# A change to a kernel

A Trainium2 kernel in raw Bass. Each change is traced through the code before it is run; then its result is given, and at the end why.

## The inputs

From the reference program:

~~~python
kernel_name = 'mk_seq_preln_d1_jaxref_r4_c3c013'
~~~

The reference program's inputs, by name, type and shape:

~~~text
L0_attn_x: float32 [4, 2048, 512]
L0_attn_time_maa_k: float32 [1, 1, 512]
L0_attn_time_maa_v: float32 [1, 1, 512]
L0_attn_time_maa_r: float32 [1, 1, 512]
L0_attn_time_maa_g: float32 [1, 1, 512]
L0_attn_time_decay: float32 [32, 1]
L0_attn_time_faaaa: float32 [32, 1]
L0_attn_Wr: float32 [512, 512]
L0_attn_Wk: float32 [512, 512]
L0_attn_Wv: float32 [512, 512]
L0_attn_Wg: float32 [512, 512]
L0_attn_Wo: float32 [512, 512]
L0_attn_gamma: float32 [512]
L0_attn_beta: float32 [512]
L0_ffn_W0: float32 [2048, 512]
L0_ffn_bias0: float32 [2048]
L0_ffn_W1: float32 [512, 2048]
L0_ffn_bias1: float32 [512]
~~~

## The kernel

This version passes the check below. Parts that the changes do not touch are left out, as marked.

~~~python
from contextlib import ExitStack
import numpy as np
import concourse.bass as bass
from concourse import mybir
F32, F16, I32, U16 = mybir.dt.float32, mybir.dt.float16, mybir.dt.int32, mybir.dt.uint16
ALU = mybir.AluOpType
ACT = mybir.ActivationFunctionType
AX = mybir.AxisListType
P = 128
C = 512
H, N = 32, 16
G = C // P
HID = 2048
Q = 64
BT, NT = 256, 2
# ... lines 16 to 31 left out
def rsqrt_step(eng, k, done, at, x, y, t):
# ... lines 33 to 36 left out
    elif k == 1:
        op = eng.tensor_scalar(y.bitcast(I32), t.bitcast(I32), -1.0, float(RSQRT_MAGIC), ALU.mult, ALU.add)
    elif k % 3 == 2:
        op = eng.tensor_tensor(t, y, y, ALU.mult)
    elif k % 3 == 0:
# ... lines 42 to 46 left out
STACK_PER = 16 * 3
STEADY = 3
# ... lines 49 to 55 stand in the diff
SQRT_BIAS = 0x1FC00000
POW2_PER = 7
def piece(n, place):
    return PIECES * n + PREPARED_AT[n].index(place) if n < 2 and place in PREPARED_AT[n] else None
def rows(t):
    return slice(P * t, P * t + P)
def by_head(ap):
    return ap.rearrange("p (h d) -> p h d", h=H)
def program(nc, ctx, a, consts, x, out, wd, nb):
    def sb(name, shape, dt=F32, own=ctx):
        return own.enter_context(nc.sbuf_tensor(name, shape, dt))
    def ps(name, shape, dt=F32):
        return ctx.enter_context(nc.psum_tensor(name, shape, dt))
    def sem(name):
        return ctx.enter_context(nc.semaphore(name))
# ... lines 71 to 76 left out
    ident = sb("ident", [P, P])
    WT = sb("WT", [P, 5, 2, G, C], F16)
    rho = sb("rho", [P, 5])
# ... lines 80 to 109 left out
    mix = sb("mix", [P, 2, 2, G, BT], F16)
    B = ps("B", [P, C])
    YT = ps("YT", [P, 3, C])
    Y = YT[:, 0:2, :]
    T32 = YT[:, 2, :]
    s_ident, s_const, s_maa, s_tin, s_b = (sem(f"s_{v}") for v in ("ident", "const", "maa", "tin", "b"))
    s_xa, s_st, s_kx, s_rx = (sem(f"s_{v}") for v in ("xa", "st", "kx", "rx"))
    s_raw = [sem(f"s_raw{t}") for t in range(PIECES)]
    s_stash = [sem(f"s_stash{t}") for t in range(PIECES)]
    s_psq, s_pm, s_pall, s_pscl, s_ptr, s_phi, s_plo = (
        sem(f"s_{v}") for v in ("psq", "pm", "pall", "pscl", "ptr", "phi", "plo"))
    s_ones = sem("s_ones")
    s_xr = [sem(f"s_xr{t}") for t in range(2)]
    s_vbd = [sem(f"s_vbd{t}") for t in range(NT)]
    s_w = [sem(f"s_w{t}") for t in range(RING)]
    s_e0, s_n, s_x, s_t = (sem(f"s_{v}") for v in ("e0", "n", "x", "t"))
    s_bn, s_va, s_rs, s_mean, s_xn, s_X, s_xT, s_carry, s_dx, s_mix, s_mh, s_ml = (
        sem(f"s_{v}") for v in ("bn", "va", "rs", "mean", "xn", "X", "xT", "carry", "dx", "mix", "mh", "ml"))
    s_xw, s_xwT = sem("s_xw"), sem("s_xwT")
    s_yw, s_ywT = sem("s_yw"), sem("s_ywT")
    s_pK, s_pR, s_pG, s_pV, s_kh, s_kl, s_rh, s_rl = (
        sem(f"s_{v}") for v in ("pK", "pR", "pG", "pV", "kh", "kl", "rh", "rl"))
    s_vh, s_vl, s_vw, s_vwh, s_vwl, s_kN, s_tg, s_gT = (
        sem(f"s_{v}") for v in ("vh", "vl", "vw", "vwh", "vwl", "kN", "tg", "gT"))
    s_sc, s_am, s_ah, s_al, s_av, s_in, s_kv, s_km, s_S, s_wsf, s_Sh, s_Sl, s_yi, s_y = (
        sem(f"s_{v}") for v in ("sc", "am", "ah", "al", "av", "in", "kv", "km", "S", "wsf", "Sh", "Sl", "yi", "y"))
    s_ylo = sem("s_ylo")
    s_sq, s_gs, s_gn, s_yn, s_yT, s_af, s_yg, s_ygh, s_ygl, s_Wo, s_x1, s_zero = (
        sem(f"s_{v}") for v in ("sq", "gs", "gn", "yn", "yT", "af", "yg", "ygh", "ygl", "Wo", "x1", "zero"))
    s_fbn, s_xh, s_fx, s_up, s_h, s_dn, s_e, s_o = (
        sem(f"s_{v}") for v in ("fbn", "xh", "fx", "up", "h", "dn", "e", "o"))
# ... lines 141 to 153 left out
    def of_rows(first, last):
        return slice(int(first > ROWS), 1 + int(last == LATER))
# ... lines 156 to 161 left out
        at = of_rows(first, last)
# ... lines 163 to 166 left out
    def dve_power_half(eng, n, k):
# ... lines 168 to 172 left out
        at = slice(EDGES[first], EDGES[last + 1])
        rsqrt_step(eng, k, s_rs, powers(n), rs_a[:, at], rs_r[:, at], rs_t[:, at])
    def dve_last_powers(eng, kind):
# ... lines 176 to 179 left out
        at = slice(EDGES[kind], EDGES[kind + 1])
# ... lines 181 to 183 left out
        at = of_rows(*has(n))
        eng.wait_ge(s_rs, powers(n) + RSQRT_STEPS)
        eng.scalar_tensor_tensor(out=rs_n[:, at, :], in0=mv[:, at, :, 0], scalar=-1.0,
                                 in1=rs_r[:, :].rearrange("p (k c) -> p k c", k=2)[:, at, 0:NT],
                                 op0=ALU.mult, op1=ALU.mult).then_inc(s_mean, 1)
    def dve_dx(eng, n):
        eng.wait_ge(s_xT, NT * (n + 1))
        eng.wait_ge(s_carry, n + 1)
        eng.tensor_tensor(dx[:, :, :], xnT[:, :, 0:BT], xnT[:, :, 1:BT + 1], ALU.subtract).then_inc(s_dx, 1)
# ... lines 193 to 208 left out
    def act_xT(eng, n):
# ... lines 210 to 213 left out
        for t in range(NT):
            eng.wait_ge(s_X, NT * n + t + 1)
            src = T32 if t else B[:, :]
            eng.activation(xnT[:, :, 1 + P * t:1 + P * t + P], src.rearrange("p (g t) -> p g t", g=G),
                           ACT.Copy).then_inc(s_xT, 1)
# ... lines 219 to 230 left out
    def act_x_join(eng, n):
# ... lines 232 to 235 left out
        src = x_wordsT.rearrange("p (h t g k) -> p h g t k", h=2, t=NT, g=G)
        dst = halves(xnT[:, :, 1:BT + 1]).rearrange("p g (t k) h -> p h g t k", t=NT)
        for h in range(2):
            eng.activation(dst[:, h], src[:, h], ACT.Copy).then_inc(s_xT, 1)
    def act_mix_hi(eng, n, m):
# ... lines 241 to 243 left out
        elif due(2 * n):
            eng.wait_ge((s_pV, s_pG)[m], 2 * n)
        eng.activation(mix[:, m % 2, 0, :, :], mixf[:, m % 2, :, :], ACT.Copy).then_inc(s_mh, 1)
    def mix_lo(eng, n, m):
        eng.wait_ge(s_mh, 4 * n + m + 1)
        eng.tensor_tensor(mix[:, m % 2, 1, :, :], mixf[:, m % 2, :, :], mix[:, m % 2, 0, :, :],
                          ALU.subtract).then_inc(s_ml, 1)
    def pe_X(eng, n, t):
        eng.wait_ge(s_xn, NT * n + t + 1)
        dst = T32 if t else B
        for g in range(G):
            tr = eng.transpose(dst[:, rows(g)], xa[:, t, rows(g)], ident[:, :])
        tr.then_inc(s_X, 1)
# ... lines 257 to 274 left out
    def act_piece_square(eng, n, j, squares):
        q = PIECES * n + j
        eng.wait_ge(s_raw[j], 16 * (n + 1))
        if due(q):
            eng.wait_ge(s_psq, q)
        eng.activation(squares, raw_piece(j), ACT.Square, accum_out=f_sum[:, q:q + 1]).then_inc(s_psq, 1)
    def dve_power(eng, k, done, at, most, root, scale):
        if k > 0:
            eng.wait_ge(done, at + k)
        if k == 0:
            op = eng.tensor_scalar(root, most, 1e-24, None, ALU.max)
        elif k == 1:
            op = eng.tensor_scalar(root.bitcast(I32), root.bitcast(I32), 1, None, ALU.logical_shift_right)
        elif k == 2:
            op = eng.tensor_scalar(root.bitcast(I32), root.bitcast(I32), 1.0, float(SQRT_BIAS), ALU.mult, ALU.add)
        elif k == 3:
            op = eng.tensor_scalar(root.bitcast(I32), root.bitcast(I32), EXP_BITS, None, ALU.bitwise_and)
        elif k == 4:
            op = eng.reciprocal(scale, root)
        elif k == 5:
            op = eng.tensor_scalar(scale, scale, KS, None, ALU.mult)
# ... lines 296 to 308 stand in the diff
        mine = tabs[:, 3 * Q + 2:3 * Q + 10]
        ep = sb("ep", [P, NT * 8], F32, own)
        up = sb("up", [P, NT * 8], F32, own)
        un = sb("un", [P, H], F32, own)
        en = sb("en", [P, H], F32, own)
        en_mine = sb("en_mine", [P, G, 8], F32, own)
# ... lines 315 to 325 stand in the diff
            return 16 * G if u in (K_, R_) else 16
        def load(eng, u):
            if u in (K_, R_):
                source = weights[u].rearrange("(b q e) c -> b e q c", b=G, q=4)
                for b in range(G):
                    eng.dma_start(raw[:, u, b, :], source[b]).then_inc(landed[u], 16)
            else:
                eng.dma_start(raw[:, u, :, :], weights[u].rearrange("(b p) c -> p b c", p=P)).then_inc(landed[u], 16)
        def act_square(eng, u):
            eng.wait_ge(landed[u], full(u))
            if due(ORDER.index(u)):
# ... lines 337 to 356 stand in the diff
                eng.activation(WT[:, u, 0, 2 * half:2 * half + 2, :], tp[at % 3], ACT.Identity,
                               scale=scl[:, u:u + 1]).then_inc(s_hi, 1)
# ... lines 359 to 368 stand in the diff
                eng.activation(wmask[:, q, :], dist, ACT.Exp, scale=ep[:, q:q + 1]).then_inc(s_x, 1)
        def act_fades(eng):
# ... lines 371 to 374 left out
        def dve_ep(eng):
            eng.wait_ge(s_e0, 1)
            for p in range(2):
                half = slice(Q * p, Q * p + Q)
                eng.tensor_scalar(ep[half, :], en[half, p:H:2], -1.0, None, ALU.mult).then_inc(s_ep, 1)
        def dve_exponents(eng):
            eng.wait_ge(s_tab, 48)
            eng.tensor_scalar(wb[:, :], en[:, :], ages[:, 0:1], None, ALU.mult).then_inc(s_n, 1)
            eng.tensor_scalar(wk[:, :], en[:, :], ages[:, 1:2], None, ALU.mult).then_inc(s_n, 1)
            for p in range(2):
                half = slice(Q * p, Q * p + Q)
# ... lines 386 to 396 left out
        def dve_tables_rest(eng):
# ... lines 398 to 406 left out
            eng.memset(flag[:, :], 1.0).then_inc(s_t, 1)
            eng.wait_ge(s_t, 7)
# ... lines 409 to 414 stand in the diff
            eng.wait_ge(s_t, 10)
            eng.reciprocal(gn_eps[:, :], gn_eps[:, :]).then_inc(s_t, 1)
# ... lines 417 to 420 left out
            eng.tensor_scalar(half_rho_g[:, :], rho[:, G_:G_ + 1], 0.5 / KS, None, ALU.mult).then_inc(s_t, 1)
            eng.tensor_tensor(out_scale[:, :], rho[:, G_:G_ + 1], rho[:, O_:O_ + 1], ALU.mult).then_inc(s_t, 1)
# ... lines 423 to 425 left out
        with nc.Block() as block:
            @block.sync
            def _(eng):
                eng.dma_start(xa[:, :, :], x_rows(x, 0)).then_inc(s_xa, 16)
                eng.dma_start(ident[:, :], consts["ident"]).then_inc(s_ident, 16)
                load(eng, K_)
# ... lines 432 to 434 left out
                load(eng, R_)
                eng.dma_start(centring[:, :], consts["centring"]).then_inc(s_const, 16)
                for u in (V_, G_, O_):
# ... lines 438 to 443 left out
                              allow_slow_non_contiguous=True).then_inc(s_b, 16)
                eng.dma_start(b1[:, :], a["L0_ffn_bias1"].partition_broadcast(P)).then_inc(s_b, 16)
# ... lines 446 to 471 stand in the diff
                eng.dma_start(tabs[:, :], consts["tabs"]).then_inc(s_tab, 16)
                eng.dma_start(un[:, :], bonus.rearrange("h o -> (h o)").partition_broadcast(P)).then_inc(s_tab, 16)
# ... lines 474 to 478 left out
                eng.wait_ge(s_tab, 48)
                eng.activation(en[:, :], en[:, :], ACT.Exp).then_inc(s_e0, 1)
                act_exps(eng, 0)
                act_square(eng, K_)
                act_norm(eng, 0)
                act_exps(eng, 1)
                act_xT(eng, 0)
                act_hi(eng, K_)
# ... lines 487 to 507 stand in the diff
                    dve_stats(eng, 0, t)
                dve_ep(eng)
                for t in range(NT):
                    dve_mean_var(eng, 0, t)
                dve_row_var(eng, -1)
                for k in range(RSQRT_STEPS):
                    dve_power_half(eng, -1, k)
# ... lines 515 to 538 stand in the diff
    rT = sb("rT", [P, 2, G, BT], F16)
    kx = sb("kx", [P, 4, G, BT], F16)
    rx = sb("rx", [P, 4, G, BT], F16)
# ... lines 542 to 550 left out
    S = sb("S", [P, C])
# ... lines 552 to 558 left out
    f_bn = sb("f_bn", [P, NT, 6])
    xh = sb("xh", [P, NT, C], F16)
    xT = sb("xT", [P, NT, G, P], F16)
    e16 = sb("e16", [P, NT, C], F16)
    sc = ps("sc", [P, 2, C])
    F = ps("F", [P, 2, C])
    x_words = att32[:, :, :].rearrange("p a c -> p (a c)").bitcast(U16)
    x_wordsT = att[:, 0, :, :].rearrange("p a c -> p (a c)").bitcast(U16)
    y_words = ygT[:, :, :].rearrange("p g t -> p (g t)").bitcast(U16)
    y_wordsT = y[:, :, :].rearrange("p t c -> p (t c)").bitcast(U16)
    def gate_at(n, half):
# ... lines 570 to 576 left out
    def pe_piece_mean(eng, k):
        eng.wait_ge(s_ones, 1)
        eng.wait_ge(s_kl, 2 * k + 2)
        if k == 0:
            eng.wait_ge(s_psq, PIECES)
            sums = f_sum[:, 0:PIECES]
        else:
            eng.wait_ge(s_pm, 1)
            sums = f_most[:, :]
        eng.matmul(piece_mean[:, 0:1] if k else piece_mean, mean_of, sums, start=True, stop=True).then_inc(s_pall, 1)
    def dve_piece_most(eng):
        eng.wait_ge(s_psq, 2 * PIECES)
        eng.tensor_reduce(f_most[:, :], f_sum[:, PIECES:2 * PIECES], AX.X, ALU.max).then_inc(s_pm, 1)
    def dve_piece_scale(eng, k):
        eng.wait_ge(s_pall, k + 1)
        at = slice(PIECES, PIECES + 1) if k else slice(0, PIECES)
        most = piece_mean[:, 0:1] if k else piece_mean
        for i in range(POW2_PER):
            dve_power(eng, i, s_pscl, POW2_PER * k, most, f_rho[:, at], f_scl[:, at])
    def piece_scale(q):
        k = q // PIECES
        at = q if q < PIECES else PIECES
        return f_scl[:, at:at + 1], POW2_PER * k + POW2_PER - 1
    def pe_prepare(eng, n, place):
        q = piece(n, place)
        if q is None:
            return
        j = q % PIECES
# ... lines 605 to 610 stand in the diff
                    src = raw_piece(j)[:, C * i + P * b:C * i + P * b + P]
                else:
                    src = raw_piece(j)[:, 2 * P * b + P * i:2 * P * b + P * i + P]
                tr = eng.transpose(F[:, i, rows(b)], src, ident[:, :])
        tr.then_inc(s_ptr, 1)
    def act_prepare(eng, n, place):
# ... lines 617 to 623 left out
        eng.activation(parts_of(q % PIECES)[:, :, 0:C], F[:, :, :], ACT.Identity, scale=scale).then_inc(s_phi, 1)
    def dve_prepare(eng, n, place):
# ... lines 626 to 632 left out
        eng.scalar_tensor_tensor(out=parts[:, :, C:2 * C], in0=F[:, :, :], scalar=scale, in1=parts[:, :, 0:C],
                                 op0=ALU.mult, op1=ALU.subtract).then_inc(s_plo, 1)
# ... lines 635 to 638 left out
    def pe_project_T(eng, out, w, n, m, half):
        for gg in range(2):
            g = 2 * half + gg
            for i, (a, b) in enumerate(PASSES):
                for kk in range(G):
                    mm = eng.matmul(out[:, gg * BT:(gg + 1) * BT], WT[:, w, a, kk, rows(g)],
# ... lines 645 to 649 left out
    def pe_K(eng, n, half):
        if due(n):
            eng.wait_ge(s_am, 8 * (n - 1) + 7 + half)
        pe_project_T(eng, sc[:, half, :], K_, n, 0, half).then_inc(s_pK, 1)
    def pe_R(eng, n, half):
        if half == 0:
            if due(n - 1):
                eng.wait_ge(s_x1, NT * (n - 1))
            pe_project_T(eng, B, R_, n, 1, 0).then_inc(s_pR, 1)
        else:
            if due(NT * n):
                eng.wait_ge(s_y, NT * n)
            pe_project_T(eng, T32, R_, n, 1, 1).then_inc(s_pR, 1)
# ... lines 663 to 668 stand in the diff
                                start=(i == 0 and kk == 0), stop=(i == 2 and kk == G - 1))
        mm.then_inc(s_pV, 1)
    def pe_yT(eng, n):
# ... lines 672 to 676 left out
        if n == 1:
            eng.wait_ge(s_pscl, POW2_PER + 1)
        for t in range(NT):
            eng.wait_ge(s_yn, NT * p + t + 1)
            for g in range(G):
                tr = eng.transpose(sc[:, t, rows(g)], y[:, t, rows(g)], ident[:, :])
            tr.then_inc(s_yT, 1)
    def pe_scores(eng, n, c):
# ... lines 685 to 691 left out
        for x in range(2):
            if c:
                eng.wait_ge(s_am, 8 * n + 2 * (c - 1) + x + 1)
            for gg in range(2):
                g = 2 * x + gg
                for q in range(4):
                    for p in range(2):
                        head = slice(Q * p, Q * p + Q)
# ... lines 700 to 724 left out
    def pe_from_state(eng, n, t):
# ... lines 726 to 730 left out
        for g in range(G):
            for i, (a, b) in enumerate(PASSES):
                for cc in range(2):
                    at = P * t + Q * cc
                    mm = eng.matmul(Y[Q * cc:Q * cc + Q, 1, rows(g)], rT[:, a, g, at:at + Q],
                                    Shl[:, cc, b, rows(g)], start=(i == 0), stop=(i == 2))
                    if g == G - 1 and i == 2:
                        mm.then_inc(s_in, 1)
    def pe_kv(eng, n, t, ahead):
        if t == 0:
            if ahead:
                eng.wait_ge(s_xT, NT * (n + 2))
# ... lines 743 to 751 left out
        for g in range(G):
            for i, (a, b) in enumerate(PASSES):
                for cc in range(2):
                    part = slice(Q * cc, Q * cc + Q)
                    dst = Y[:, 1, rows(g)] if cc else T32[:, rows(g)]
                    mm = eng.matmul(dst, kN[part, a, g, t, :], vw[part, t, b, rows(g)],
# ... lines 758 to 760 left out
    def pe_G(eng, n, half, ahead):
        if half == 0:
            pe_mixed(eng, n, 3)
            eng.wait_ge(s_rl, 2 * n + 1)
            if ahead:
                eng.wait_ge(s_xT, NT * (n + 1) + 1)
        else:
            eng.wait_ge(s_gT, 2 * n + 1)
        pe_project_T(eng, B, G_, n, 3, half).then_inc(s_pG, 1)
    def pe_Wo(eng, n, t):
# ... lines 771 to 779 left out
        for i, (a, b) in enumerate(PASSES):
            for kk in range(G):
                mm = eng.matmul(B[:, :], yg[:, a, kk, rows(t)], WT[:, O_, b, kk, :],
                                start=(i == 0 and kk == 0), stop=(i == 2 and kk == G - 1))
        mm.then_inc(s_Wo, 1)
    def up_place(f, j):
        return Y[:, j % 2, :] if f >= nb - 2 else F[:, j % 2, :]
    def pe_up(eng, n, j):
        f = n - 2
        use = UNITS * f + j
        eng.wait_ge(s_w[use % RING], 16 * (use // RING + 1))
        if j == 0:
            eng.wait_ge(s_fx, 16 * (f + 1))
        if j >= 2:
            eng.wait_ge(s_h, NH * f + 2 * (j - 2) + 2)
        elif f == nb - 2:
            eng.wait_ge(s_y, NT * nb)
        elif f == nb - 1:
            eng.wait_ge(s_h, NH * f)
        elif due(f):
            eng.wait_ge(s_e, NT * (f - 1) + j + 1)
        else:
            eng.wait_ge(s_plo, 2 * PIECES)
        for i in range(2):
            for a in range(2):
                for kk in range(G):
                    mm = eng.matmul(up_place(f, j)[:, i * BT:(i + 1) * BT],
                                    ring[:, use % RING, i, a * C + kk * P:a * C + (kk + 1) * P], xT[:, :, kk, :],
                                    start=(kk == 0 and a == 0), stop=(kk == G - 1 and a == 1))
        mm.then_inc(s_up, 1)
    LAST_PARTS = ((0, 0, C, 2), (1, 0, C // 2, 1), (1, C // 2, C // 2, 1))
    def last_place(t, at, width):
        return sc[:, 0, 0:width] if at else F[:, t, at:at + width]
    def pe_last_down(eng):
        f = nb - 1
        eng.wait_ge(s_h, NH * nb)
        for t, at, width, count in LAST_PARTS:
            for j in range(4, 8):
# ... lines 818 to 820 left out
                for i in range(2):
                    k = 2 * j + i
                    for a in range(2):
                        mm = eng.matmul(last_place(t, at, width), hT[:, k, rows(t)],
# ... lines 825 to 827 left out
    def pe_down_of_last(eng, j):
        f = nb - 1
        use = UNITS * f + 8 + j
        eng.wait_ge(s_w[use % RING], 16 * (use // RING + 1))
        eng.wait_ge(s_h, NH * f + 2 * j + 2)
        for i in range(2):
            k = 2 * j + i
            for t, at, width, _ in LAST_PARTS:
# ... lines 836 to 839 left out
                for a in range(2):
                    mm = eng.matmul(last_place(t, at, width), hT[:, k, rows(t)],
# ... lines 842 to 844 left out
    def pe_down(eng, f, j):
# ... lines 846 to 848 left out
        use = UNITS * f + 8 + j
# ... lines 850 to 852 left out
        for i in range(2):
            k = 2 * j + i
            for t in range(NT):
                if k == 0 and f == nb - 2:
                    eng.wait_ge(s_e, NT * (f - 1) + t + 1)
                elif k == 0:
                    eng.wait_ge(s_h, NH * (f + 1) - 2 * (NT - 1 - t))
                for a in range(2):
                    mm = eng.matmul(F[:, t, :], hT[:, k, rows(t)], ring[:, use % RING, i, a * C:(a + 1) * C],
                                    start=(k == 0 and a == 0), stop=(k == NH - 1 and a == 1))
        mm.then_inc(s_dn, 1)
    def pe_next_X(eng, n):
        eng.wait_ge(s_rl, 2 * n + 1)
        pe_X(eng, n + 1, 0)
        eng.wait_ge(s_rl, 2 * n + 2)
        pe_X(eng, n + 1, 1)
    def pe_after_attention(eng, n):
        for j in range(4, 8):
            pe_down(eng, n - 3, j)
# ... lines 872 to 880 stand in the diff
    def pe_step(eng, n):
        att_n, tail, ff, ahead, late = in_step(n)
# ... lines 883 to 891 left out
        if late:
# ... lines 893 to 895 left out
        if late:
# ... lines 897 to 900 left out
        if late:
            pe_down(eng, n - 3, 6)
        if att_n:
            pe_R(eng, n, 1)
            pe_prepare(eng, n, "R1")
# ... lines 906 to 917 stand in the diff
        if att_n:
            pe_V(eng, n, 1)
            pe_prepare(eng, n, "V1")
        if ff:
            pe_up(eng, n, 1)
        if tail and not y_by_dma(n - 1):
            pe_yT(eng, n)
        if ff:
            pe_up(eng, n, 2)
        if att_n:
            pe_prepare(eng, n, "X1")
        if ff:
            pe_up(eng, n, 3)
# ... lines 931 to 935 left out
        if ff:
            pe_up(eng, n, 4)
# ... lines 938 to 940 left out
        if ff:
            pe_up(eng, n, 5)
# ... lines 943 to 945 left out
        if ff:
            pe_up(eng, n, 6)
# ... lines 948 to 952 left out
        if ff:
            pe_up(eng, n, 7)
# ... lines 955 to 958 left out
        if ff:
# ... lines 960 to 963 left out
        if ff:
# ... lines 965 to 967 left out
        if ff:
# ... lines 969 to 972 left out
        if ff:
            pe_down(eng, n - 2, 3)
    def dve_lo(eng, projected, dst, half):
        g2 = slice(2 * half, 2 * half + 2)
        return eng.scalar_tensor_tensor(out=dst[:, 1, g2, :], in0=projected.rearrange("p (g t) -> p g t", g=2),
                                        scalar=1.0 / KS, in1=dst[:, 0, g2, :], op0=ALU.mult, op1=ALU.subtract)
    def dve_K_lo(eng, n, half):
        eng.wait_ge(s_kh, 2 * n + half + 1)
        dve_lo(eng, sc[:, half, :], kT, half).then_inc(s_kl, 1)
    def dve_R_lo(eng, n, half):
        eng.wait_ge(s_rh, 2 * n + half + 1)
        dve_lo(eng, T32 if half else B[:, :], rT, half).then_inc(s_rl, 1)
# ... lines 985 to 994 left out
        at = NT + H * t
        eng.tensor_tensor(by_head(y[:, t, :]), by_head(y[:, t, :]),
                          rs_r[:, at:at + H].unsqueeze(2).to_broadcast([P, H, N]), ALU.mult).then_inc(s_yn, 1)
    def dve_gated(eng, n):
        eng.wait_ge(s_af, G * (n + 1))
        for half in range(2):
            g2 = slice(2 * half, 2 * half + 2)
            eng.tensor_tensor(ygT[:, g2, :], ygT[:, g2, :], gT[:, gate_at(n, half), :, :], ALU.mult).then_inc(s_yg, 1)
    def dve_residual(eng, n, t):
        eng.wait_ge(s_xr[n % 2], 16 * (n // 2 + 1))
        eng.wait_ge(s_Wo, NT * n + t + 1)
        eng.scalar_tensor_tensor(out=x1[:, n % 2, t, :], in0=B[:, :], scalar=out_scale[:, 0:1],
# ... lines 1007 to 1031 left out
    def dve_weights_lo(eng, n, c):
        for x in range(2):
            eng.wait_ge(s_ah, 8 * n + 2 * c + x + 1)
            eng.tensor_tensor(att[:, c % 2, 1, C * x:C * x + C], att32[:, x, :], att[:, c % 2, 0, C * x:C * x + C],
                              ALU.subtract).then_inc(s_al, 1)
    def dve_state(eng, n, c):
        eng.wait_ge(s_kv, NCH * n + c + 1)
        dst = kv[:, :].rearrange("p (g c) -> p g c", g=G)
        src = (Y[:, 1, :] if c % 2 else T32).rearrange("p (g c) -> p g c", g=G)
        mask = headmask[:, :].unsqueeze(1).to_broadcast([P, G, P])
        if c < NCH - 1:
            eng.tensor_tensor(dst, src, mask, ALU.mult).then_inc(s_km, 1)
# ... lines 1044 to 1061 left out
        at = gate_at(n, half)
        eng.scalar_tensor_tensor(out=gT[:, at, :, :], in0=gT[:, at, :, :], scalar=1.0,
                                 in1=B[:, :].rearrange("p (g t) -> p g t", g=2),
                                 op0=ALU.add, op1=ALU.mult).then_inc(s_gT, 1)
    def dve_take_y(eng, n, t):
# ... lines 1067 to 1076 left out
        dst = y[:, t, :].rearrange("p (k q d) -> p k q d", k=2, q=8)
        sums = yi[:, :].rearrange("p (k q d) -> p k q d", k=2, q=8)
        eng.tensor_tensor(sums, halves[:, :, :, 1, :], sums, ALU.add).then_inc(s_ylo, 1)
        eng.wait_ge(s_ylo, NT * n + t + 1)
        eng.tensor_tensor(dst, halves[:, :, :, 0, :], sums, ALU.add).then_inc(s_y, 1)
# ... lines 1082 to 1098 left out
        for i, (t, at, width, count) in enumerate(LAST_PARTS):
# ... lines 1100 to 1133 left out
        for half in range(2):
# ... lines 1135 to 1190 left out
    def dve_step(eng, n):
        att_n, tail, ff, ahead, late = in_step(n)
# ... lines 1193 to 1204 left out
            for _ in range(min(count, len(mixes))):
                dve_mix(eng, n, *mixes.pop(0))
# ... lines 1207 to 1212 stand in the diff
            if tail:
                dve_variance(eng, n - 1, 1)
            if ahead:
# ... lines 1216 to 1221 stand in the diff
            mixing(1)
            if tail:
# ... lines 1224 to 1228 left out
            for k in range(RSQRT_STEPS):
                dve_power_half(eng, n, k)
                if att_n:
                    if k == 1 and not early:
                        dve_K_lo(eng, n, 0)
                    elif k == 6:
                        dve_K_lo(eng, n, 1)
                    elif k == 8 and not early:
# ... lines 1237 to 1243 left out
        if n > nb:
            dve_e(eng, n - 3)
        if att_n:
            if n == 0:
                dve_piece_scale(eng, 0)
            if n == 1:
# ... lines 1250 to 1257 stand in the diff
            dve_vw(eng, n, 0)
            if ahead:
# ... lines 1260 to 1265 stand in the diff
            dve_V_lo(eng, n, 1)
            dve_prepare(eng, n, "V1")
# ... lines 1268 to 1309 left out
    def act_project_hi(eng, projected, at, dst, half, src, made):
        eng.wait_ge(projected, at)
        eng.activation(dst[:, 0, 2 * half:2 * half + 2, :], src.rearrange("p (g t) -> p g t", g=2), ACT.Copy,
# ... lines 1313 to 1318 left out
    def act_R_hi(eng, n, half):
# ... lines 1320 to 1322 left out
        act_project_hi(eng, s_pR, 2 * n + half + 1, rT, half, T32 if half else B[:, :], s_rh)
    def act_V_hi(eng, n, t):
# ... lines 1325 to 1327 left out
        eng.activation(vN[:, t, 0, :, :].rearrange("p a (q d) -> p a q d", d=N),
                       Y[:, t, :].rearrange("p (q a d) -> p a q d", a=2, d=N), ACT.Copy, scale=1.0 / KS).then_inc(s_vh, 1)
# ... lines 1330 to 1334 left out
    def act_gated(eng, n):
# ... lines 1336 to 1338 left out
        for g in range(G):
            dst = ygT[:, g, :].rearrange("p (t i) -> p t i", t=NT)
            eng.activation(dst, dst if y_by_dma(n) else sc[:, :, rows(g)], ACT.Identity, bias=bet[:, g:g + 1],
# ... lines 1342 to 1348 left out
    def act_y_join(eng, n):
        eng.wait_ge(s_ywT, 16 * (n + 2 - STEADY))
        src = y_wordsT.rearrange("p (h t g k) -> p h g t k", h=2, t=NT, g=G)
        dst = halves(ygT[:, :, :]).rearrange("p g (t k) h -> p h g t k", t=NT)
        for h in range(2):
            eng.activation(dst[:, h], src[:, h], ACT.Copy).then_inc(s_yT, 1)
    def act_gated_hi(eng, n):
# ... lines 1356 to 1358 left out
        for t in range(NT):
            eng.activation(yg[:, 0, :, rows(t)], ygT[:, :, rows(t)], ACT.Copy).then_inc(s_ygh, 1)
# ... lines 1361 to 1378 left out
    def act_square(eng, n, t):
        eng.wait_ge(s_y, NT * n + t + 1)
        eng.activation(ysq[:, :], y[:, t, :], ACT.Square).then_inc(s_sq, 1)
# ... lines 1382 to 1385 left out
        at = EDGES[LATER]
# ... lines 1387 to 1403 left out
    def act_steady(eng, n, ahead):
# ... lines 1405 to 1443 left out
        act_square(eng, n, 0)
# ... lines 1445 to 1447 left out
        if ahead:
            act_square(eng, n, 1)
    def act_after_attention(eng, n):
        act_fnorm(eng, n - 2)
        act_square(eng, n - 1, 1)
# ... lines 1453 to 1460 left out
    def act_step(eng, n):
        att_n, tail, ff, ahead, late = in_step(n)
# ... lines 1463 to 1465 left out
        if n == nb:
            act_after_attention(eng, n)
# ... lines 1468 to 1481 stand in the diff
            act_mix_hi(eng, n, 2)
            act_K_hi(eng, n, 1)
        if ff:
# ... lines 1485 to 1496 stand in the diff
            act_prepare(eng, n, "R1")
            act_V_hi(eng, n, 0)
# ... lines 1499 to 1501 left out
        if ff:
# ... lines 1503 to 1507 left out
        if ff:
# ... lines 1509 to 1511 left out
        if ff:
            act_gelu(eng, n, 2)
        if ff and not att_n:
# ... lines 1515 to 1518 left out
        if ff and att_n:
# ... lines 1520 to 1526 left out
        if ff:
# ... lines 1528 to 1533 left out
        if ff:
# ... lines 1535 to 1540 left out
        if ff:
# ... lines 1542 to 1544 left out
        if ff:
            act_gelu(eng, n, 7)
        if att_n:
            act_weights_hi(eng, n, 2)
            act_prepare(eng, n, "sc2")
            act_square(eng, n, 0)
            if n == 0:
                act_piece_square(eng, 1, 0, squares)
                act_piece_square(eng, 1, 1, squares)
            act_state_hi(eng, n, 2)
            if n == 0:
                act_piece_square(eng, 1, 2, squares)
            act_weights_hi(eng, n, 3)
            act_prepare(eng, n, "sc3")
            if n == 0:
                act_piece_square(eng, 1, 3, squares)
            act_state_hi(eng, n, 3)
            if n == 0:
                act_piece_square(eng, 1, 4, squares)
            act_square(eng, n, 1)
    def pool_gated_lo(eng, n):
        for t in range(NT):
            eng.wait_ge(s_ygh, NT * n + t + 1)
            eng.tensor_tensor(yg[:, 1, :, rows(t)], ygT[:, :, rows(t)], yg[:, 0, :, rows(t)],
                              ALU.subtract).then_inc(s_ygl, 1)
    def pool_state_lo(eng, n, c):
        eng.wait_ge(s_Sh, NCH * n + c + 1)
        b = (c + 1) % 2
        eng.tensor_tensor(Shl[:, b, 1, :], S[:, :], Shl[:, b, 0, :], ALU.subtract).then_inc(s_Sl, 1)
# ... lines 1574 to 1577 left out
    def pool_step(eng, n):
        att_n, tail, ff, ahead, late = in_step(n)
        if late and n < nb + 2:
            pool_o(eng, n - 3)
        if att_n:
            for t in range(NT):
                eng.wait_ge(s_vwh, NT * n + t + 1)
                eng.tensor_tensor(vw[:, t, 1, :], vw32[:, :], vw[:, t, 0, :], ALU.subtract).then_inc(s_vwl, 1)
# ... lines 1586 to 1604 left out
    def sp_stack(eng, dst, src, which, landed):
        for i in range(3):
            eng.dma_start(dst[i:P:4, :, :, :], src[:, PASSES[i][which], :, :]).then_inc(landed, 16)
# ... lines 1608 to 1618 left out
    def sp_fx(eng, f):
        eng.wait_ge(s_xh, NT * (f + 1))
        if due(f):
            eng.wait_ge(s_up, 8 * f)
        eng.dma_start_transpose(xT[:, :, :, :].rearrange("p t g c -> p (t g) c"),
                                xh[:, :, :].rearrange("p t c -> p (t c)")).then_inc(s_fx, 16)
# ... lines 1625 to 1637 left out
    def sp_steady(eng, n, ahead):
        use = UNITS * (n - 2) - 4 + RING - 1
# ... lines 1640 to 1642 left out
        sp_fx(eng, n - 2)
# ... lines 1644 to 1666 left out
    def sp_step(eng, n):
        att_n, tail, ff, ahead, late = in_step(n)
# ... lines 1669 to 1671 left out
        use = UNITS * (n - 2) - 4 + RING - 1
        if n > nb and ff:
            sp_fx(eng, n - 2)
# ... lines 1675 to 1682 stand in the diff
            sp_k_tokens(eng, n)
        if late:
# ... lines 1685 to 1689 left out
        if late:
# ... lines 1691 to 1695 left out
        if late and n < nb + 2:
# ... lines 1697 to 1703 left out
        if ff:
# ... lines 1705 to 1709 left out
        if ff:
# ... lines 1711 to 1718 left out
        if ff:
# ... lines 1720 to 1742 left out
        if ff:
# ... lines 1744 to 1815 left out
~~~

## The check

Each version is built for the chip and then run in the instruction-level simulator with its race detector on. The run must end, and the outputs must be finite and agree with the reference within bounds. A version can fail by a data race, a semaphore race, a deadlock, NaN or inf, wrong values, a read of memory that it has not written, or a refusal by the build. The simulator fills memory that was never written with NaN and refuses most reads of bytes that still belong to an earlier tile.

## Change 1, to the kernel above

~~~diff
--- before.py
+++ after.py
@@ -49,7 +49,6 @@
 BY_DMA = STEADY + 1
 K_, R_, V_, G_, O_ = range(5)
 ORDER = (K_, R_, V_, G_, O_)
-TOGETHER = ((K_,), (R_,), (V_, G_, O_))
 PIECES = 8
 PREPARED_AT = (("R1", "V0", "V1", "G0", "sc1", "G1", "sc2", "sc3"),
                ("V0", "V1", "X1", "G0", "sc1", "G1", "sc2", "sc3"))
@@ -296,13 +295,21 @@
         else:
             op = eng.tensor_scalar(root, root, 1.0 / KS, None, ALU.mult)
         op.then_inc(done, 1)
+    scl = sb("scl", [P, 5])
+    s_wlo = sem("s_wlo")
+    def dve_weight_lo(eng, u, half, src):
+        at = 2 * ORDER.index(u) + half
+        eng.wait_ge(s_wlo, at)
+        two = slice(2 * half, 2 * half + 2)
+        eng.scalar_tensor_tensor(out=WT[:, u, 1, two, :], in0=src, scalar=scl[:, u:u + 1],
+                                 in1=WT[:, u, 0, two, :], op0=ALU.mult, op1=ALU.subtract).then_inc(s_wlo, 1)
     def prepare():
         own = ctx.enter_context(ExitStack())
         raw = sb("raw", [P, 5, G, C], F32, own)
         centring = sb("centring", [P, P], F32, own)
         junk = sb("junk", [P, G * C], F32, own)
         sums = sb("sums", [P, 5], F32, own)
-        scl = sb("scl", [P, 5], F32, own)
+        means = sb("means", [P, P], F32, own)
         tabs = sb("tabs", [P, 3 * Q + 2 + 8], F32, own)
         dist, after, same = (tabs[:, Q * k:Q * k + Q] for k in range(3))
         ages = tabs[:, 3 * Q:3 * Q + 2]
@@ -315,11 +322,11 @@
         ec = sb("ec", [P, G], F32, own)
         diag = sb("diag", [P, NT * 8, Q], F32, own)
         tp4 = own.enter_context(nc.psum_tensor("tp4", [P, 2, 2, C], F32))
-        tp = (tp4[:, 0, :, :], tp4[:, 1, :, :], Y)
+        tp = (tp4[:, 1, :, :], tp4[:, 0, :, :], Y)
         landed = [own.enter_context(nc.semaphore(f"landed{u}")) for u in range(5)]
-        s_tab, s_sum, s_all, s_tr, s_hi, s_lo = (
-            own.enter_context(nc.semaphore(f"s_{v}")) for v in ("tab", "sum", "all", "tr", "hi", "lo"))
-        s_scl = [own.enter_context(nc.semaphore(f"s_scl{u}")) for u in range(len(TOGETHER))]
+        s_tab, s_means, s_sum, s_all, s_tr, s_hi = (
+            own.enter_context(nc.semaphore(f"s_{v}")) for v in ("tab", "means", "sum", "all", "tr", "hi"))
+        s_scl = [own.enter_context(nc.semaphore(f"s_scl{u}")) for u in ORDER]
         s_ep = own.enter_context(nc.semaphore("s_ep"))
         nq = NT * 8
         def full(u):
@@ -337,20 +344,19 @@
                 eng.wait_ge(s_sum, ORDER.index(u))
             eng.activation(junk[:, :], raw[:, u, :, :].rearrange("p b c -> p (b c)"), ACT.Square,
                            accum_out=sums[:, u:u + 1]).then_inc(s_sum, 1)
-        def columns(together):
-            return slice(together[0], together[-1] + 1)
-        def pool_most(eng, k):
-            at = columns(TOGETHER[k])
-            eng.wait_ge(s_sum, ORDER.index(TOGETHER[k][-1]) + 1)
-            eng.partition_all_reduce(sums[:, at], sums[:, at], P, bass.bass_isa.ReduceOp.max).then_inc(s_all, 1)
-        def dve_scale(eng, k):
-            at = columns(TOGETHER[k])
-            eng.wait_ge(s_all, k + 1)
+        def pe_mean(eng, u):
+            eng.wait_ge(s_means, 1)
+            eng.wait_ge(s_sum, ORDER.index(u) + 1)
+            if u == R_:
+                eng.wait_ge(s_xT, 1)
+            eng.matmul(B[:, u:u + 1], means[:, :], sums[:, u:u + 1], start=True, stop=True).then_inc(s_all, 1)
+        def dve_scale(eng, u):
+            at = slice(u, u + 1)
+            eng.wait_ge(s_all, ORDER.index(u) + 1)
             for i in range(POW2_PER - 1):
-                dve_power(eng, i, s_scl[k], 0, sums[:, at], rho[:, at], scl[:, at])
-            eng.wait_ge(s_scl[k], POW2_PER - 1)
+                dve_power(eng, i, s_scl[u], 0, B[:, at], rho[:, at], scl[:, at])
         def act_hi(eng, u):
-            eng.wait_ge(s_scl[min(u, len(TOGETHER) - 1)], POW2_PER - 1)
+            eng.wait_ge(s_scl[u], POW2_PER - 1)
             for half in range(2):
                 at = 2 * ORDER.index(u) + half
                 eng.wait_ge(s_tr, at + 1)
@@ -359,10 +365,8 @@
         def dve_lo(eng, u):
             for half in range(2):
                 at = 2 * ORDER.index(u) + half
-                two = slice(2 * half, 2 * half + 2)
                 eng.wait_ge(s_hi, at + 1)
-                eng.scalar_tensor_tensor(out=WT[:, u, 1, two, :], in0=tp[at % 3], scalar=scl[:, u:u + 1],
-                                         in1=WT[:, u, 0, two, :], op0=ALU.mult, op1=ALU.subtract).then_inc(s_lo, 1)
+                dve_weight_lo(eng, u, half, tp[at % 3])
         def act_exps(eng, half):
             eng.wait_ge(s_ep, 2)
             for q in range(nq // 2 * half, nq // 2 * (half + 1)):
@@ -409,6 +413,8 @@
             eng.memset(flag[:, 0:nb + 1:T // BT], 0.0).then_inc(s_t, 1)
         def dve_factors(eng):
             eng.wait_ge(s_t, 8)
+            for u in ORDER:
+                eng.wait_ge(s_scl[u], POW2_PER - 1)
             eng.tensor_tensor(gn_eps[:, :], rho[:, K_:K_ + 1], rho[:, R_:R_ + 1], ALU.mult).then_inc(s_t, 1)
             eng.wait_ge(s_t, 9)
             eng.tensor_tensor(gn_eps[:, :], gn_eps[:, :], rho[:, V_:V_ + 1], ALU.mult).then_inc(s_t, 1)
@@ -446,26 +452,41 @@
             @block.tensor
             def _(eng):
                 eng.wait_ge(s_ident, 16)
-                for u in ORDER:
-                    eng.wait_ge(landed[u], full(u))
-                    if u == V_:
-                        eng.wait_ge(s_const, 16)
-                    for half in range(2):
-                        at = 2 * ORDER.index(u) + half
-                        if at >= 3:
-                            eng.wait_ge(s_lo, at - 2)
-                        for i in range(2):
-                            for b in range(G):
-                                dst = tp[at % 3][:, i, rows(b)]
-                                src = raw[:, u, b, rows(2 * half + i)]
-                                if u == V_:
-                                    tr = eng.matmul(dst, src, centring[:, :], start=True, stop=True)
-                                else:
-                                    tr = eng.transpose(dst, src, ident[:, :])
-                        tr.then_inc(s_tr, 1)
-                    if u == K_:
-                        for t in range(NT):
-                            pe_X(eng, 0, t)
+                def transposes(u, half):
+                    if half == 0:
+                        eng.wait_ge(landed[u], full(u))
+                        if u == V_:
+                            eng.wait_ge(s_const, 16)
+                    at = 2 * ORDER.index(u) + half
+                    if at >= 3:
+                        eng.wait_ge(s_wlo, at - 2)
+                    for i in range(2):
+                        for b in range(G):
+                            dst = tp[at % 3][:, i, rows(b)]
+                            src = raw[:, u, b, rows(2 * half + i)]
+                            if u == V_:
+                                tr = eng.matmul(dst, src, centring[:, :], start=True, stop=True)
+                            else:
+                                tr = eng.transpose(dst, src, ident[:, :])
+                    tr.then_inc(s_tr, 1)
+                transposes(K_, 0)
+                transposes(K_, 1)
+                pe_mean(eng, K_)
+                eng.wait_ge(s_scl[K_], 1)
+                for t in range(NT):
+                    pe_X(eng, 0, t)
+                transposes(R_, 0)
+                pe_mean(eng, R_)
+                transposes(R_, 1)
+                transposes(V_, 0)
+                pe_mean(eng, V_)
+                transposes(V_, 1)
+                pe_mean(eng, G_)
+                transposes(G_, 0)
+                transposes(G_, 1)
+                transposes(O_, 0)
+                pe_mean(eng, O_)
+                transposes(O_, 1)
             @block.scalar
             def _(eng):
                 eng.dma_start(en[:, :], decay.rearrange("h o -> (h o)").partition_broadcast(P)).then_inc(s_tab, 16)
@@ -487,21 +508,18 @@
                 act_square(eng, R_)
                 act_mix_hi(eng, 0, 0)
                 act_fades(eng)
+                act_square(eng, V_)
                 act_hi(eng, R_)
-                act_square(eng, V_)
                 act_square(eng, G_)
+                act_hi(eng, V_)
                 act_square(eng, O_)
                 act_mix_hi(eng, 0, 1)
-                act_hi(eng, V_)
-                for j in range(2):
-                    act_piece_square(eng, 0, j, junk[:, 0:2 * C])
                 act_hi(eng, G_)
                 act_hi(eng, O_)
-                act_piece_square(eng, 0, 2, junk[:, 0:2 * C])
+                act_piece_square(eng, 0, 0, junk[:, 0:2 * C])
             @block.gpsimd
             def _(eng):
-                for k in range(len(TOGETHER)):
-                    pool_most(eng, k)
+                eng.memset(means[:, :], 1.0 / P).then_inc(s_means, 1)
             @block.vector
             def _(eng):
                 for t in range(NT):
@@ -515,24 +533,26 @@
                 dve_row_mean(eng, -1)
                 eng.memset(xnT[:, :, 0:1], 0.0).then_inc(s_carry, 1)
                 dve_exponents(eng)
-                dve_scale(eng, 0)
+                dve_scale(eng, K_)
                 dve_tables(eng)
                 eng.wait_ge(s_maa, 64)
                 dve_dx(eng, 0)
                 for g in range(G):
                     dve_mix(eng, 0, 0, g)
                 dve_lo(eng, K_)
-                dve_scale(eng, 1)
+                dve_scale(eng, R_)
                 for g in range(G):
                     dve_mix(eng, 0, 1, g)
                 mix_lo(eng, 0, 0)
                 dve_lo(eng, R_)
+                dve_scale(eng, V_)
+                dve_lo(eng, V_)
+                dve_scale(eng, G_)
                 dve_tables_rest(eng)
-                dve_scale(eng, 2)
+                dve_scale(eng, O_)
                 mix_lo(eng, 0, 1)
                 dve_factors(eng)
-                for u in (V_, G_, O_):
-                    dve_lo(eng, u)
+                dve_lo(eng, G_)
         own.close()
     prepare()
     kT = sb("kT", [P, 2, G, BT], F16)
@@ -605,6 +625,8 @@
         eng.wait_ge(s_raw[j], 16 * (n + 1))
         if due(q):
             eng.wait_ge(s_plo, q)
+        else:
+            eng.wait_ge(s_wlo, 10)
         for i in range(2):
             for b in range(G):
                 if n == 0:
@@ -663,6 +685,8 @@
     def pe_V(eng, n, t):
         if due(NT * n):
             eng.wait_ge(s_yi if t else s_y, NT * n)
+        elif t == 0:
+            eng.wait_ge(s_wlo, 9)
         for i, (a, b) in enumerate(PASSES):
             for kk in range(G):
                 mm = eng.matmul(Y[:, t, :], mix[:, 0, a, kk, rows(t)], WT[:, V_, b, kk, :],
@@ -872,9 +896,10 @@
         for j in range(2):
             pe_up(eng, n, j)
         pe_yT(eng, n)
-        for j in range(2, 8):
+        for j in range(2, 7):
             pe_up(eng, n, j)
         pe_Wo(eng, n, 0)
+        pe_up(eng, n, 7)
         pe_Wo(eng, n, 1)
         for j in range(4):
             pe_down(eng, n - 2, j)
@@ -906,12 +931,14 @@
         if late:
             pe_down(eng, n - 3, 7)
         if att_n:
-            if n < 2:
-                pe_piece_mean(eng, n)
+            if n == 0:
+                pe_piece_mean(eng, 0)
             pe_mixed(eng, n, 2)
             pe_V(eng, n, 0)
             if n < STEADY:
                 pe_next_X(eng, n)
+            if n == 1:
+                pe_piece_mean(eng, 1)
             pe_prepare(eng, n, "V0")
         if ff:
             pe_up(eng, n, 0)
@@ -1207,6 +1234,8 @@
         if n <= nb + 1:
             if early:
                 mixing(G)
+            if n == 0:
+                dve_weight_lo(eng, O_, 0, Y)
             if ahead:
                 dve_stats(eng, n + 1, 0)
             mixing(1)
@@ -1216,6 +1245,8 @@
                 dve_stats(eng, n + 1, 1)
             if att_n and early:
                 dve_K_lo(eng, n, 0)
+            if n == 0:
+                dve_weight_lo(eng, O_, 1, F[:, :, :])
             if ahead:
                 for t in range(NT):
                     dve_mean_var(eng, n + 1, t)
@@ -1250,8 +1281,6 @@
                 dve_piece_most(eng)
             dve_R_lo(eng, n, 0)
             dve_R_lo(eng, n, 1)
-            if n == 1:
-                dve_piece_scale(eng, 1)
             dve_prepare(eng, n, "R1")
             if late:
                 dve_e(eng, n - 3)
@@ -1260,6 +1289,8 @@
                 dve_carry(eng, n + 1)
             eng.tensor_scalar(wsf[:, :], ws[:, :], flag[:, n + 1:n + 2], None, ALU.mult).then_inc(s_wsf, 1)
             dve_V_lo(eng, n, 0)
+            if n == 1:
+                dve_piece_scale(eng, 1)
             dve_prepare(eng, n, "V0")
             mix_lo(eng, n, 3)
             dve_vw(eng, n, 1)
@@ -1468,14 +1499,14 @@
             return
         squares = xh[:, :, :].rearrange("p t c -> p (t c)")
         if n == 0:
-            for j in range(3, 6):
+            for j in range(1, 3):
                 act_piece_square(eng, 0, j, squares)
         if n == 1:
             act_piece_square(eng, 1, 5, squares)
         if att_n:
             act_K_hi(eng, n, 0)
         if n == 0:
-            act_piece_square(eng, 0, 6, squares)
+            act_piece_square(eng, 0, 3, squares)
         if n == 1:
             act_piece_square(eng, 1, 6, squares)
         if att_n:
@@ -1485,12 +1516,17 @@
             act_fnorm(eng, n - 2)
         if att_n:
             if n == 0:
-                act_piece_square(eng, 0, 7, squares)
+                act_piece_square(eng, 0, 4, squares)
+                act_piece_square(eng, 0, 5, squares)
             if n == 1:
                 act_piece_square(eng, 1, 7, squares)
             act_R_hi(eng, n, 0)
             act_mix_hi(eng, n, 3)
+            if n == 0:
+                act_piece_square(eng, 0, 6, squares)
             act_R_hi(eng, n, 1)
+            if n == 0:
+                act_piece_square(eng, 0, 7, squares)
         if ahead:
             act_norm(eng, n + 1)
         if att_n:
@@ -1675,8 +1711,11 @@
         if late:
             sp_weights(eng, use)
             sp_weights(eng, use + 1)
+        if n == nb:
+            sp_fx(eng, n - 2)
+        if late:
             sp_weights(eng, use + 2)
-        if n <= nb and ff:
+        if n < nb and ff:
             sp_fx(eng, n - 2)
         if att_n:
             sp_kx(eng, n)
~~~

### Trace

1. Hunks in order.
- `TOGETHER` is removed.
- `scl` moves to `ctx`. New `s_wlo` and `dve_weight_lo`, which writes `WT[:, u, 1]`.
- New `means` [128,128]. `tp` becomes `(tp4[:,1], tp4[:,0], Y)`. `s_lo` goes, `s_means` comes, and `s_scl` has five semaphores.
- `pool_most` is replaced by `pe_mean`, a matmul into `B[:, u:u+1]`. `dve_scale` reads `B` and loses its trailing wait.
- `dve_lo` calls `dve_weight_lo`. `dve_factors` waits on all `s_scl`.
- The prepare queues of TensorE, ScalarE, GpSimd and VectorE are reordered, and `dve_lo(O_)` leaves prepare.
- `pe_prepare` waits `s_wlo` 10 and `pe_V` waits `s_wlo` 9.
- `pe_up(n, 7)`, `pe_piece_mean(1)`, `dve_piece_scale(1)`, the piece squares and `sp_fx` move.
- `dve_step(0)` reads `Y` and `F` for the `O_` low halves.

2. Slots of `tp`. With `at = 2u + half`, slot `at % 3` gives:
- K0 `tp4[:,1]`, K1 `tp4[:,0]`, R0 `Y`
- R1 `tp4[:,1]`, V0 `tp4[:,0]`, V1 `Y`
- G0 `tp4[:,1]`, G1 `tp4[:,0]`, O0 `Y`
- O1 (at 9) `tp4[:,1]`

`s_wlo` counts in the order of `at`: K gives 1 and 2, R 3 and 4, V 5 and 6, G 7 and 8. `transposes` waits `s_wlo >= at - 2`: R1 waits 1 (K0 freed slot 0), V1 waits 3, O0 waits 6, O1 waits 7 (G0). Each `dve_lo` first waits `s_hi, at + 1`, so the ScalarE read of the slot is finished as well. Slot reuse is ordered.

3. Bank `B` under `pe_mean` and `pe_X`. `pe_mean(K_)` writes column 0. `dve_power` reads `most` only at k = 0, which raises `s_scl[K_]` to 1. `eng.wait_ge(s_scl[K_], 1)` stands before `pe_X(0, 0)` overwrites `B`, so that pair closes.
`act_xT` reads `B` for t = 0 and raises `s_xT` to 1. `pe_mean(R_)` waits for `s_xT, 1`, which closes the next pair.

4. Can `pe_mean(u)` write the bank while `dve_scale` of the previous weight reads it? The Trainium skill, page "PSUM — Partial Sum Buffer", states that different columns of one bank still collide.
- `pe_mean(V_)` follows `transposes(V_, 0)`, which waits `s_wlo` 2. That is `dve_lo(K_)`, issued before `dve_scale(R_)`, so it does not order the pair.
- Its own wait `s_sum >= 3` is `act_square(V_)`, issued before `act_hi(R_)`. What precedes it on ScalarE is `act_mix_hi(0, 0)` and `act_fades`. The first waits on mixes issued before `dve_scale(R_)`; the waits of `act_fades` are left out.
- No printed line orders the write of column 2 against the VectorE read of column 1. A bank conflict is possible here.
- `pe_mean(G_)` follows `transposes(V_, 1)`, which waits `s_wlo` 3, issued before `dve_scale(V_)`. It also waits `s_sum >= 4`, which is `act_square(G_)`, behind `act_hi(R_)` only. So the write of column 3 and the read of column 2 in `dve_scale(V_)` are likewise unordered by printed lines.
- `pe_mean(O_)` follows O0, which waits `s_wlo` 6, issued before `dve_scale(G_)`. `act_square(O_)` sits behind `act_hi(V_)`. The same gap exists for columns 4 and 3.

The bytes are disjoint in all three cases. The exposure is at bank level and depends on the schedule.

5. Deadlock in prepare, followed along the queues.
- TensorE: `pe_mean(K_)` needs `act_square(K_)`, which precedes `act_norm` and `act_xT` on ScalarE.
- VectorE: `dve_scale(K_)` comes before `dve_dx`, so `s_scl[K_]` 1 arrives, then `pe_X`, `act_xT` and `dve_dx`.
- `act_hi(K_)` needs `s_scl[K_]` 6 and `s_tr` 2, both met.
- `dve_lo(K_)` frees R1. `pe_mean(R_)` needs `act_square(R_)`, placed before `act_hi(R_)`.
- `dve_scale(V_)` needs `pe_mean(V_)` after V0 (`s_wlo` 2), met.
- `dve_scale(O_)` needs `pe_mean(O_)` after G1 (`s_wlo` 5) and O0 (`s_wlo` 6), both from `dve_lo(V_)`, which is earlier on VectorE.
- `dve_lo(G_)` needs `act_hi(G_)`, which needs `s_scl[G_]` and `s_tr` 8, met.
- O1 needs `s_wlo` 7 from `dve_lo(G_)`.

No cycle appears in the printed lines.

6. The removed trailing wait on `s_scl`. `dve_weight_lo` reads `scl[:, u]` after `s_hi`, and `act_hi` waits `s_scl[u]` 6. k = 5 is the last write of `scl`, so this is covered through ScalarE. `dve_factors` waits on all five before reading `rho`. The O halves in `dve_step(0)` have no `s_hi` wait and rest on the end of the prepare block.

7. Operands. `means` is written by a GpSimd memset in SBUF, with `s_means` waited on. The matmul is fp32 [128,128] by [128,1] into PSUM, the form of `pe_piece_mean`. `tensor_scalar` and `scalar_tensor_tensor` each take one PSUM tensor input, which the PSUM page allows. The scale becomes a power of two of the mean, not the maximum. A mean over 128 partitions is at most 128 times smaller, the root about 11 times, and `rho` compensates. `KS` is left out, so fp16 headroom cannot be computed.

8. The O0 read. `Y` is written by `transposes(O_, 0)` under its own name `YT`. `pe_V(0, 0)` waits `s_wlo` 9 before overwriting it. `T32` is a separate bank. This read has a writer and a guard.

9. The O1 read: `dve_weight_lo(eng, O_, 1, F[:, :, :])`. Who writes `F` before it?
- The O1 data was written to `tp4[:, 1]`, and `own.close()` frees `tp4`.
- PSUM banks in allocation order: `B` 0, `YT` 1 to 3, `tp4` 4 to 7. After the close, `sc` takes 4 and 5 and `F` takes 6 and 7, the banks of `tp4[:, 1]`. The swap of `tp` places O1 in exactly those bytes.
- Writers under the name `F` are `pe_prepare`, `pe_up`, `pe_down` and `pe_last_down`. `pe_prepare` for q = 0 now waits `s_wlo` 10, which is the increment of this very read. `pe_up`, `pe_down` and `pe_last_down` follow later on TensorE.
- So no instruction writes `F` before the read. The bytes still belong to `tp4`, and the simulator refuses such a read of bytes that belong to an earlier tile.

This holds on every schedule, in step 0.

10. Remaining places. Piece squares run j = 0 in prepare, then 1 to 7 in order, so `s_psq` still counts up to 8. `pe_piece_mean(0)` waits 8 before `pe_V(0, 0)`, and square 7 follows `act_R_hi(0, 1)`, fed by an earlier `pe_R`. In step 1 the first piece is "V0", and both the mean and the scale now sit just before it. The `pe_up(n, 7)` and `sp_fx` moves come at the end of the run and keep their own waits.

11. Weighing. The bank-level gaps on `B` in step 4 come earlier, in prepare, but touch disjoint bytes, depend on timing, and may be closed by lines left out. The read of `F` in step 9 is certain and has no writer under its name. The forecast is a refused read of another tile's bytes at `dve_weight_lo(eng, O_, 1, F[:, :, :])`, with a bank conflict on `B` as the second candidate.

Verdict before the run: it reads memory that it has not written, or goes out of bounds (chance of passing: 5 in 100).

### Result

The version failed with a data race.

~~~text
PsumBankConflict: PSUM bank conflict (core 0): PE WRITE(B) and the earlier DVE READ(B) both use PSUM bank 0, partitions 0-31, and nothing orders them: the earlier instruction is DVE instruction #42 and engine PE is only synchronized with DVE instructions through #41.
Prior Instruction I-371 : DVE TensorScalarPtr wait:S[s_all]>=2 out=[dt.float32@rho_set+1:[[5, 128], [1, 1]]] in=[dt.float32@B_set+1:[[512, 128], [1, 1]], 0.000000000000000000000001] op0=AluOpType.max reverse0=False op1=AluOpType.bypass reverse1=False apply_transpose=False is_tensor_scalar_addr=False is_scalar_tensor_tensor=False is_tensor_tensor_scan=False negate_second_output=False  update:S[s_scl1]++1
Current Instruction I-151 :  PE Matmult wait:S[s_sum]>=3 out=[dt.float32@B_set+2:[[512, 128], [1, 1]]] in=[dt.float32@sums_set+2:[[5, 128], [1, 1]], dt.float32@means_set:[[128, 128], [1, 128]]] start_tensor_calc=True stop_tensor_calc=True tile_size=(128, 128) tile_position=(0, 0)  update:S[s_all]++1
~~~

## Trying a fix

Step 4 of the trace found this: `pe_mean(V_)`, I-151, writes column 2 of `B` unordered against DVE read I-371 of column 1. Each later mean must wait for `s_scl[u - 1]` 1; in `pe_mean` this also mends `G_` and `O_`.

~~~diff
--- before.py
+++ after.py
@@ -350,4 +350,6 @@
             if u == R_:
                 eng.wait_ge(s_xT, 1)
+            elif u != K_:
+                eng.wait_ge(s_scl[u - 1], 1)
             eng.matmul(B[:, u:u + 1], means[:, :], sums[:, u:u + 1], start=True, stop=True).then_inc(s_all, 1)
         def dve_scale(eng, u):
~~~

The k = 0 step is the only reader of `B` in `dve_scale`, so count 1 closes each of the three pairs. No cycle arises in the printed queues: each awaited scale needs only earlier TensorE work. The remaining risk is a hidden second fault, chiefly the read of `F` over the bytes of `tp4`; it is physically the intended bank, and the end of the prepare block likely orders it. Chance of passing: 77 in 100.

The patched version read memory that it had not written, or went out of bounds.

~~~text
RuntimeError: Attempt to read data for psum tensor F (id: 5) accessed memory that's potentially conflicting with
  - tp4 (line 324, 
~~~

### A second try, on top of the first

The run shows that the first fault is gone, and the read that step 9 of the trace named now shows. The message, cut after "line 324", refuses a read of `F` on bytes of `tp4`. `O_` half 1 has `at` 9, so it is transposed into `tp[0]`, which is `tp4[:, 1, :, :]`. `own.close()` frees that tensor, `F` takes its banks, and `dve_weight_lo(eng, O_, 1, F[:, :, :])` reads before anything wrote `F`. The swap of `tp` placed the data well, but the tensor's life ends too early. A repair has to keep one tensor alive from write to read: `tp4` belongs to `ctx`, and `sc` and `F` become its halves. Moving the read back into `prepare` would undo the deferral. `Y` and `scl` already live in `ctx`.

~~~diff
--- before.py
+++ after.py
@@ -297,4 +297,5 @@
         op.then_inc(done, 1)
     scl = sb("scl", [P, 5])
+    tp4 = ps("tp4", [P, 2, 2, C])
     s_wlo = sem("s_wlo")
     def dve_weight_lo(eng, u, half, src):
@@ -322,5 +323,4 @@
         ec = sb("ec", [P, G], F32, own)
         diag = sb("diag", [P, NT * 8, Q], F32, own)
-        tp4 = own.enter_context(nc.psum_tensor("tp4", [P, 2, 2, C], F32))
         tp = (tp4[:, 1, :, :], tp4[:, 0, :, :], Y)
         landed = [own.enter_context(nc.semaphore(f"landed{u}")) for u in range(5)]
@@ -583,6 +583,6 @@
     xT = sb("xT", [P, NT, G, P], F16)
     e16 = sb("e16", [P, NT, C], F16)
-    sc = ps("sc", [P, 2, C])
-    F = ps("F", [P, 2, C])
+    sc = tp4[:, 0, :, :]
+    F = tp4[:, 1, :, :]
     x_words = att32[:, :, :].rearrange("p a c -> p (a c)").bitcast(U16)
     x_wordsT = att[:, 0, :, :].rearrange("p a c -> p (a c)").bitcast(U16)
~~~

The deferred read now names the tensor that the transposes wrote, and `pe_prepare` still waits for `s_wlo` 10 before overwriting it. PSUM stays at eight banks: one for `B`, three for `YT`, four for `tp4`. Indexing a view works for `Y` and `tp` already. The risk is a left-out line that needs `sc` or `F` as a whole tensor, or a later ordering fault in step 0 or 1; the printed counts show none. Chance of passing: 77 in 100.

The patched version passed the check.

The pass bears out both causes: three unordered pairs closed, and one tensor from write to deferred read (not run on a chip). The patch cures the race, and the wait for count 1 adds no more order than the read of `B` needs. `sc` and `F` as views are the same banks as in step 9, so that hunk mends the tensor's lifetime, not an order. By those banks the instructions touch the same bytes with and without the hunk, so it only quiets the check and changes nothing that a chip would do. That the transposes of `O_` are ordered before the deferred reads rests on the end of the `nc.Block` in `prepare`; the check reported no race there. The hunk gives up separate tensors; the deferral stays. The waits for `G_` and `O_` were not tested alone.

## Why change 1 failed

Two rules decide. By the Trainium skill, page "PSUM — Partial Sum Buffer", two engines on one bank and quadrant must be ordered, even at different columns. Before the change no such pair existed in `prepare`'s scaling: `pool_most` reduced `sums` in SBUF.

The second rule is the check's own: most reads of bytes that still belong to an earlier tile, made under a new tensor's name, are refused. Before the change `dve_lo(O_)` read `tp` inside `prepare`, before `own.close()`.

A chip is exposed to the race too: when the two accesses overlap in time, that page reports a collision error and wrong data for the reader, here feeding `rho` and `scl` (not run).

The trace in hindsight. Step 4 named the reported pair; step 11 misranked it: the gaps "touch disjoint bytes, depend on timing, and may be closed by lines left out". Step 4 had itself cited that disjoint columns collide. Timing dependence was assumed, in step 11 and already in step 4's closing "depends on the schedule": the check objects when nothing orders the pair, so an unordered pair in `prepare` is met before step 0.

Omitted lines could not close every gap. `act_fades` precedes `act_square(eng, V_)`, which `dve_scale(eng, V_)` needs through `pe_mean`, so it cannot wait on that read. `act_square(eng, G_)` follows with only `act_hi(eng, R_)` between. The column 3 write against the column 2 read was therefore unordered on printed lines.

Step 9 was right about the refused read: it showed once the race was gone. The verdict thus named a fault that the check does refuse, but the second one that it meets. The first try's forecast had that read before it and weighed it too lightly: the intended bank and an ordered write do not make the bytes belong to `F`.

To carry over. When a change puts several small matmul outputs in different columns of one PSUM bank, check that each write is ordered, by its own wait or through other waits, after every earlier read that another engine makes in the same bank and quadrants. Rank an unordered same-bank pair by its place in the program, not as a matter of timing. When a read is deferred past the close of a tensor's scope, let the tensor live as long as the read.
